# A change to a kernel

A Trainium2 kernel in Tile. Each change is traced through the code before it is run; then its result is given, and at the end why.

## The inputs

From the reference program:

~~~python
kernel_name = 'mk_adaln_d2_jaxref_r4_b434e5'
~~~

The reference program's inputs, by name, type and shape:

~~~text
L0_attn_hidden_states: float32 [4, 1024, 256]
L0_attn_Wq: float32 [256, 256]
L0_attn_Wk_down: float32 [64, 256]
L0_attn_Wv_down: float32 [64, 256]
L0_attn_q_to_latent: float32 [16, 16, 64]
L0_attn_v_up: float32 [16, 64, 16]
L0_attn_Wout: float32 [256, 256]
L0_ffn_Wr: float32 [256, 16]
L0_ffn_br: float32 [16]
L0_ffn_W1: float32 [16, 256, 256]
L0_ffn_b1: float32 [16, 256]
L0_ffn_g1: float32 [16, 256]
L0_ffn_be1: float32 [16, 256]
L0_ffn_W2: float32 [16, 256, 256]
L0_ffn_b2: float32 [16, 256]
L0_c: float32 [4, 256]
L0_wmod: float32 [256, 1536]
L1_attn_w_qkv: float32 [768, 256]
L1_attn_w_proj: float32 [256, 256]
L1_attn_b_proj: float32 [256]
L1_attn_w_dwc: float32 [256, 3]
L1_attn_b_dwc: float32 [256]
L1_ffn_router_w: float32 [256, 8]
L1_ffn_router_b: float32 [8]
L1_ffn_expert_w: float32 [8, 256, 256]
L1_ffn_expert_b: float32 [8, 256]
L1_c: float32 [4, 256]
L1_wmod: float32 [256, 1536]
~~~

## The kernel

This version passes the check below. Parts that the changes do not touch are left out, as marked.

~~~python
from contextlib import ExitStack
import concourse.bass as bass
import concourse.tile as tile
from concourse import mybir
from concourse.masks import make_identity
from concourse._compat import with_exitstack
F32 = mybir.dt.float32
I32 = mybir.dt.int32
AF = mybir.ActivationFunctionType
ALU = mybir.AluOpType
AX = mybir.AxisListType
PSUM = bass.MemoryType.PSUM
P = 128
B, N, C = 4, 1024, 256
NT = N // P
CC = C // P
H, D, L = 16, 16, 64
NG = 4
E0, E1 = 16, 8
# ... lines 20 to 26 stand in the diff
    def __init__(self):
        self.tasks, self.riders = [], []
        self.over = 0
    def step(self, pieces=1, rides=1):
        pieces -= self.over
        while pieces > 0 and self.tasks:
            done = next(self.tasks[0], None)
            if done is None:
                self.tasks.pop(0)
            else:
                pieces -= done
        self.over = max(-pieces, 0)
        for _ in range(rides):
            if self.riders and next(self.riders[0], self) is self:
                self.riders.pop(0)
    def finish_tasks(self):
        while self.tasks:
            self.step(rides=0)
    def drain(self):
        while self.tasks or self.riders:
            self.step()
def bcast(ap, axis, n):
    shape = list(ap.shape)
    shape.insert(axis, n)
    return ap.unsqueeze(axis).to_broadcast(shape)
def rsqrt(nc, pool, out, var, n, eps):
    half = pool.tile([P, n], F32, tag="rs_half", name="rs_half")
# ... lines 54 to 70 stand in the diff
    mv = work.tile([P, NT, 2], F32, tag="ln_mv", name="ln_mv")
    rstd = work.tile([P, NT], F32, tag="ln_rstd", name="ln_rstd")
    for t in range(NT):
        nc.vector.bn_stats(st[:, t, :], k.x[b][:, t, :])
        nc.vector.bn_aggr(mv[:, t, :], st[:, t, :])
# ... lines 76 to 80 left out
def layer_norm_T(k, b, hT, layer, psum, psum_tag):
    for _ in layer_norm_steps(k, b, hT, layer, psum, psum_tag):
        pass
def layer_norm_steps(k, b, hT, layer, psum, psum_tag):
    nc, pool = k.nc, k.work
    mv, rstd = k.statistics.pop((layer, b), None) or (yield from row_statistics(k, pool, b))
# ... lines 87 to 89 left out
    def normalised(q):
        if k.xn is not None:
# ... lines 92 to 94 left out
        for i in range(4):
            t = 4 * q + i
            if k.scalar_norm:
                nc.scalar.activation(
                    xn[:, i, :], k.x[b][:, t, :], AF.Identity,
                    bias=nmr[:, t : t + 1], scale=rstd[:, t : t + 1],
# ... lines 101 to 109 left out
    for q in range(2):
        for cc in range(CC):
            ps = psum.tile([P, 512], F32, tag=psum_tag, name="ps_lnT")
            for i in range(4):
                nc.tensor.transpose(
                    ps[:, i * P : (i + 1) * P], xn[:, i, cc * P : (cc + 1) * P], k.ident
                )
            scale = k.modT[layer][:, 2 + cc, b : b + 1]
            shift = k.modT[layer][:, cc, b : b + 1]
            dst = hT[:, cc, q * 512 : (q + 1) * 512]
            if cc == 0 and not k.scalar_norm:
                nc.vector.tensor_scalar(dst, ps, scale, shift, ALU.mult, ALU.add)
            else:
                nc.scalar.activation(dst, ps, AF.Identity, bias=shift, scale=scale)
# ... lines 124 to 126 left out
def setup_mod(k, layer, psum, tiles):
    nc = k.nc
    w, r, sign, mag = tiles
    pr = psum.tile([P, 512], F32, name="ps_rows")
    for cc in range(CC):
        for i in range(3):
            nc.tensor.matmul(
                pr[32 * i : 32 * i + 32, :], lhsT=k.sc[:, layer, cc], rhs=w[i][:, cc],
# ... lines 135 to 146 stand in the diff
            nc.vector.tensor_scalar(r[rows, scale], r[rows, scale], 1.0, None, ALU.add)
        if gate is not None:
            g = r[rows, gate]
            nc.vector.tensor_scalar(sign[rows], g, 0.0, 2.0, ALU.is_ge, ALU.mult)
            nc.vector.scalar_tensor_tensor(mag[rows], g, -1.0, g, ALU.mult, ALU.max)
            nc.vector.tensor_scalar(mag[rows], mag[rows], 0.25, None, ALU.max)
            nc.vector.scalar_tensor_tensor(g, sign[rows], -1.0, mag[rows], ALU.add, ALU.mult)
        nc.sync.dma_start(k.rows[layer][:, 16 * p : 16 * p + 512], r[rows])
SHIFT, SCALE, GATE = range(3)
def spread_rows(k, pool, layer, part, which, name, b0=0, nb=B):
    t = pool.tile([P, nb, C], F32, tag=name, name=name, bufs=1)
    lo = (3 * which + part) * C
    k.nc.sync.dma_start(t, bcast(k.rows[layer][b0 : b0 + nb, lo : lo + C], 0, P))
    return t
def add_gated(k, b, t, n, value, gate):
    nc = k.nc
    nc.gpsimd.tensor_tensor(value, value, bcast(gate, 1, n), ALU.mult)
    xs = k.x[b][:, t : t + n, :]
    nc.gpsimd.tensor_tensor(xs, xs, value, ALU.add)
# ... lines 166 to 180 left out
SUM_LO, SUM_HI = 2.0**-80, 2.0**40
def attention0(ctx, k, a, after_batch=lambda b: None):
    nc = k.nc
    k.scalar_norm = False
    wp = ctx.enter_context(k.tc.tile_pool(name="a0_w", bufs=1, reuse_waits="tile"))
# ... lines 186 to 196 left out
    hT = wp.tile([P, CC, N], F32, tag="hT", name="hT")
    vs[0] = wp.tile([P, NT, H, 32], F32, tag="v0", name="v0")
    k.work = work = ctx.enter_context(k.tc.tile_pool(name="a0_work", bufs=2, reuse_waits="tile"))
    ps_s = ctx.enter_context(k.tc.tile_pool(name="a0_ps_s", bufs=3, space=PSUM, reuse_waits="tile"))
    ps_o = ctx.enter_context(k.tc.tile_pool(name="a0_ps_o", bufs=1, space=PSUM, reuse_waits="tile"))
    ps_m = ctx.enter_context(k.tc.tile_pool(name="a0_ps_m", bufs=1, space=PSUM, reuse_waits="tile"))
    class Spread:
        early, turn = True, 0
        def tile(self, shape, dtype, tag=None, name=None):
            self.turn += 1
            if self.early and self.turn % 4:
                full = ps_s.tile([P, 2, 512], dtype, tag="s", name=name)[:, 0, :]
            else:
                full = ps_m.tile([P, 512], dtype, tag="m", name=name)
            size = 1
            for n in shape[1:]:
                size *= n
            full = full[: shape[0], :size]
            if len(shape) == 2:
                return full
            names = "abc"[: len(shape) - 1]
            return full.rearrange(
                f"p ({' '.join(names)}) -> p {' '.join(names)}", **dict(zip(names, shape[1:]))
            )
# ... lines 221 to 223 left out
    for dst, name in ((wkd, "wkd"), (q2l, "q2l"), (wvd, "wvd"), (vup, "vup"), (wq, "wq"), (wo, "wo")):
# ... lines 225 to 234 left out
    for cc in range(CC):
        ps = misc.tile([P, 2, C], F32, name="ps_wkv")
# ... lines 237 to 250 left out
    recs = k.recs
# ... lines 252 to 303 left out
        for ps in pair:
# ... lines 305 to 315 left out
    def finish(b, g, o, qc, po, onT):
        turned = work.tile([P, 16, 32], F32, tag="turned", name="turned")
        nc.vector.transpose(turned.rearrange("p n d -> p (n d)"), po)
        rec = recs[:, 8 * b + 4 * g + 2 * o + qc].rearrange("p i j -> p (i j)")
# ... lines 320 to 325 left out
    def project(b, onT):
        wg = work.tile([P, CC, C], F32, tag="wg", name="wg", bufs=1)
        nc.vector.tensor_tensor(wg, wo, bcast(gates.pop(b), 1, CC), ALU.mult)
        for t in range(0, NT, 2):
# ... lines 330 to 336 left out
            xs = k.x[b][:, t : t + 2, :]
# ... lines 338 to 342 left out
    around = k.around.tasks
    def sums():
        for b in range(B):
            on = ons[b % 2]
            for g in range(2):
                for o in range(2):
                    for qc, pieces in enumerate(SUMS):
# ... lines 350 to 360 left out
                        finish(b, g, o, qc, po, on)
            projects.append(project(b, on))
            around.append(projects[-1])
            after_batch(b)
    k.misc = misc
    around.append(prepare(0, 0))
    k.around.finish_tasks()
    setup_mod(k, 1, misc, mod)
    misc.early = False
    with k.tc.manual_schedule(engines={mybir.EngineType.Pool}):
        summing = sums()
        wanted = next(summing)
        for n, (b, g, o, u) in enumerate(units):
            if n == 8:
                k.clear_rows()
            if (o, u) == (0, 0):
                while (b, g) not in ready:
                    k.around.step(rides=0)
                coming = (b, 1) if g == 0 else (b + 1, 0)
                if coming[0] < B:
                    around.insert(0, prepare(*coming))
            while wanted is not None and wanted <= n - 2:
                wanted = next(summing, None)
            exps[b, g, o, u] = scores(b, g, o, u)
            k.around.step(2 if b in (1, 2) and n % 4 == 3 else 1)
        misc.early = True
        for _ in summing:
            pass
        while projects[-1] in around:
# ... lines 390 to 399 stand in the diff
    flag = pool.tile([1, 1], I32, tag="flag", name="flag")
    nc.gpsimd.memset(ones, 1.0)
    good = pool.tile([P, 1], F32, tag="good", name="good")
    nc.vector.tensor_reduce(good, k.good, AX.X, ALU.add)
    ps = psum.tile([1, 1], F32, tag="m", name="ps_good")
    nc.tensor.matmul(ps, lhsT=good, rhs=ones, start=True, stop=True)
    assert not k.fits
    whole = 3 * B * N * H + SORTS * P
    nc.vector.tensor_scalar(flag, ps, float(whole) - 0.5, None, ALU.is_lt)
# ... lines 409 to 412 left out
def attention0_general(ctx, k, a):
    nc = k.nc
    k.xn, k.scalar_norm = None, False
    wp = ctx.enter_context(k.tc.tile_pool(name="a0_w", bufs=1, reuse_waits="tile"))
    k.work = work = ctx.enter_context(k.tc.tile_pool(name="a0_work", bufs=2, reuse_waits="tile"))
    ps_s = ctx.enter_context(k.tc.tile_pool(name="a0_ps_s", bufs=2, space=PSUM, reuse_waits="tile"))
    ps_t = ctx.enter_context(k.tc.tile_pool(name="a0_ps_t", bufs=2, space=PSUM, reuse_waits="tile"))
    ps_o = ctx.enter_context(k.tc.tile_pool(name="a0_ps_o", bufs=2, space=PSUM, reuse_waits="tile"))
# ... lines 421 to 426 left out
    for dst, name in ((wkd, "wkd"), (q2l, "q2lp"), (wq, "wqp"), (wvd, "wvd"), (vup, "vup"), (wo, "wo")):
        nc.scalar.dma_start(dst, a[name])
    gate = spread_rows(k, wp, 0, GATE, 0, "gate_a0")
    wk = wp.tile([P, CC, NG * P], F32, tag="wk", name="wk")
    wv = wp.tile([P, CC, C], F32, tag="wv", name="wv")
    for cc in range(CC):
        ps = ps_o.tile([P, 512], F32, tag="o", name="ps_wk")
        nc.tensor.matmul(ps, lhsT=wkd[:, cc * P : (cc + 1) * P], rhs=q2l, start=True, stop=True)
        nc.vector.tensor_copy(wk[:, cc, :], ps)
        ps = ps_o.tile([P, 512], F32, tag="o", name="ps_wv")
# ... lines 437 to 461 left out
    def prepare(b, g):
        if g == 0:
            hT = batch["hT"] = work.tile([P, CC, N], F32, tag="hT", name="hT", bufs=1)
# ... lines 465 to 478 left out
        hT = batch["hT"]
# ... lines 480 to 482 left out
        for dst, w in ((qT, wq), (kT, wk)):
# ... lines 484 to 528 left out
    def attend(b, g, on):
# ... lines 530 to 555 left out
        for qc in range(2):
# ... lines 557 to 567 left out
            pt = ps_o.tile([P, 4, 4, 32], F32, tag="o", name="ps_oT")
# ... lines 569 to 572 left out
            rec = work.tile([P, 4, 4], F32, tag="rec", name="rec")
# ... lines 574 to 579 left out
    def project(b, on):
        for t in range(0, NT, 2):
            pt = ps_o.tile([P, 2, CC, P], F32, tag="o", name="ps_onT")
# ... lines 583 to 602 left out
    for n, (b, g) in enumerate(groups):
        if g == 0:
            on = work.tile([P, NT, C], F32, tag="on", name="on", bufs=1)
        coming = prepare(*groups[n + 1]) if n + 1 < len(groups) else iter(())
# ... lines 607 to 618 left out
    at = pool.tile([P, nt, ne], F32, tag=f"at_{name}", name=f"at_{name}")
# ... lines 620 to 633 left out
def route_logits(k, hT, wr, br, ne, work, logits):
    nc = k.nc
    ps = k.misc.tile([P, P], F32, tag="m", name="ps_route")
    for cc in range(CC):
# ... lines 638 to 642 left out
    turned = work.tile([P, P], F32, tag="turned", name="turned", bufs=1)
    nc.vector.tensor_copy(turned, ps)
    yield 1
    pt = k.misc.tile([P, 4, 32], F32, tag="m", name="ps_logits")
# ... lines 647 to 661 left out
PARTS = ((0, 1), (2,), (3,))
HB = 2
HT = HB * NT
# ... lines 665 to 674 left out
        self.tiles, self.most = held_tiles(k, nt * P * ns, ne), most_tiles(nt * P * ns, ne)
        self.before = pool.tile([P, P], F32, tag="before", name="before")
# ... lines 677 to 699 left out
        other.nt, other.tiles, other.most = nt, held_tiles(self.k, rows, self.ne), most_tiles(rows, self.ne)
# ... lines 701 to 710 left out
        ps = k.misc.tile([P, 2, nt, ne], F32, tag="m", name="ps_rank")
# ... lines 712 to 744 left out
        at = pool.tile([P, nt, ne], F32, tag="at_second", name="at")
# ... lines 746 to 796 left out
class Rows:
    def __init__(self, k, tiles, name):
        self.k, self.tiles = k, tiles
# ... lines 800 to 804 left out
    def part(self, tiles):
        return self.ap[tiles[0] * P : (tiles[-1] + 1) * P, :].rearrange("(t p) c -> p t c", p=P)
    def load(self, dst, tiles):
        i = self.k.nc.sync.dma_start(dst, self.part(tiles)).ins
# ... lines 809 to 814 left out
def routed_rows(k, work, b, statistics, scale, shift, wr, br, ne, logits, scalar):
    nc = k.nc
    mv, rstd = statistics
    if scalar:
        nc.vector.scalar_tensor_tensor(mv[:, :, 0], mv[:, :, 0], -1.0, rstd, ALU.mult, ALU.mult)
    def normalised(q):
        h = work.tile([P, 4, C], F32, tag="h", name="h")
        for i in range(4):
            t = 4 * q + i
            if scalar:
                k.pin(nc.scalar.activation(
                    h[:, i], k.x[b][:, t], AF.Identity, bias=mv[:, t, 0:1], scale=rstd[:, t : t + 1]
                ))
                continue
            k.pin(nc.vector.scalar_tensor_tensor(
                h[:, i], k.x[b][:, t], mv[:, t, 0:1], scale, ALU.subtract, ALU.mult
            ))
            nc.vector.scalar_tensor_tensor(
                h[:, i], h[:, i], rstd[:, t : t + 1], shift, ALU.mult, ALU.add
            )
            if i % 2:
# ... lines 836 to 841 stand in the diff
        nc.sync.dma_start(k.rows_in[b].part(range(4 * q, 4 * q + 4)), h)
        return h
    h = yield from normalised(0)
    for q in range(2):
        hT = work.tile([P, CC, 512], F32, tag="hT", name="hT", bufs=1)
        for cc in range(CC):
            ps = k.misc.tile([P, 512], F32, tag="m", name="ps_lnT")
            for i in range(4):
# ... lines 850 to 856 stand in the diff
                yield 1
        yield from route_logits(k, hT, wr, br, ne, work, logits[:, 4 * q : 4 * q + 4])
class Experts0:
    def __init__(self, k, a):
        self.k, self.a = k, a
# ... lines 862 to 865 left out
        keep = self.keep = self.kept.enter_context(
            k.tc.tile_pool(name="f0_keep", bufs=2, reuse_waits="tile")
        )
        rt = self.rt = self.routing.enter_context(
            k.tc.tile_pool(name="f0_route", bufs=1, reuse_waits="tile")
        )
        self.work = self.routing.enter_context(
            k.tc.tile_pool(name="f0_rows", bufs=2, reuse_waits="tile")
        )
        self.wr, self.br = load_router(k, rt, a["wr"], a["br"], E0)
        self.g1 = rt.tile([E0, C], F32, tag="g1", name="g1")
        self.be1 = rt.tile([E0, C], F32, tag="be1", name="be1")
        nc.sync.dma_start(self.g1, a["g1"])
        nc.sync.dma_start(self.be1, a["be1"])
        self.sorting = Sorting(k, rt, E0, 2, HT)
    def rows(self, b, scalar):
        k, rt = self.k, self.rt
        hf, i = divmod(b, HB)
        if i == 0:
            self.scale, self.shift = (
# ... lines 886 to 889 left out
        statistics = yield from row_statistics(k, self.work, b)
# ... lines 891 to 894 left out
    def sort(self, hf):
        k, rt, keep, sorting, logits = self.k, self.rt, self.keep, self.sorting, self.logits
# ... lines 897 to 910 left out
        pt = k.misc.tile([P, 2, CC, sorting.tiles], F32, tag="m", name="ps_gain")
# ... lines 912 to 920 left out
        part = keep.tile([P, 2, HT], F32, tag="part", name="part")
# ... lines 922 to 932 left out
    def send(self, hf, index):
# ... lines 934 to 939 left out
        coming = [fetch(0), fetch(2)]
# ... lines 941 to 948 left out
    def run(self, early):
# ... lines 950 to 952 left out
        with k.tc.using_default_side("right"):
            wp = stack.enter_context(k.tc.tile_pool(name="f0_w", bufs=1, reuse_waits="tile"))
# ... lines 955 to 971 left out
        def fetch(hf, tiles):
            xss = []
            for i in range(0, len(tiles), 2):
                xs = rows.pop(0)
# ... lines 976 to 980 left out
        def arrive(tiles, xss):
            xTs = []
            for i, xs in zip(range(0, len(tiles), 2), xss):
# ... lines 984 to 992 left out
                xT = work.tile([P, 2, CC, P], F32, tag="xT", name="xT", bufs=3)
# ... lines 994 to 1036 left out
        def turned(hf, tiles, at, h):
            gain = self.state[hf][2]
            n = len(tiles)
            acts = []
            for i in range(0, n, 2):
                m = min(2, n - i)
                pt = ps_t.tile([P, 2, CC, P], F32, tag="t", name="ps_hT")
                for j in range(m):
                    for cc in range(CC):
                        tr = nc.tensor.transpose(
                            pt[:, j, cc], h[:, i + j, cc * P : (cc + 1) * P], k.ident
                        )
                        if j == cc == 0:
                            k.pin(tr)
                act = work.tile([P, 2, CC, P], F32, tag="act", name="act")
                for j in range(m):
                    for cc in range(CC):
                        t = tiles[i + j]
                        o = nc.scalar.activation(
                            act[:, j, cc], pt[:, j, cc], AF.Gelu,
                            bias=gain[:, 1, cc, t : t + 1], scale=gain[:, 0, cc, t : t + 1],
                        )
                        if j == cc == 0:
                            k.pin(o)
                acts.append(act)
            return acts
        def output(hf, tiles, at, acts):
            n = len(tiles)
            for i in range(0, n, 2):
                m = min(2, n - i)
                po = ps_o.tile([P, 2, C], F32, tag="o", name="ps_y")
                for j in range(m):
                    for cc in range(CC):
                        mm = nc.tensor.matmul(
                            po[:, j], lhsT=acts[i // 2][:, j, cc], rhs=w2[:, cc, bass.ds(at[i + j], C)],
                            start=cc == 0, stop=cc == CC - 1,
                        )
                        if j == cc == 0:
                            k.pin(mm)
# ... lines 1076 to 1081 left out
                nc.sync.dma_start(k.results0[hf].part(tiles[i : i + m]), y[:, :m])
                k.around.step(rides=1 + i // 2)
        if not early:
            k.around.tasks += [self.rows(0, True), self.rows(1, True), self.sort(0)]
            k.around.drain()
            k.around.tasks += [self.rows(2, True), self.rows(3, True), self.sort(1)]
            k.around.drain()
        groups = [
            (hf, list(range(g, min(g + GT, sorting.tiles))))
            for hf in range(B // HB)
            for g in range(0, sorting.tiles, GT)
        ]
        most = len(groups) // (B // HB)
        def second_half():
            k.around.drain()
            self.routing.close()
            self.back = self.kept.enter_context(
# ... lines 1099 to 1111 stand in the diff
        waiting = []
# ... lines 1113 to 1122 stand in the diff
                second_half()
            if n + 2 < len(groups):
                coming.append(fetch(*groups[n + 2]))
            normalised(*now)
            waiting.append((hf, *now[:3]))
            if last:
                output(*last[:3], acts)
            if n == most + 1:
# ... lines 1131 to 1137 stand in the diff
        k.awaited = self.combine(1)
        k.around.tasks.append(k.awaited)
        stack.close()
    def next_statistics(self, b):
        self.k.statistics[1, b] = yield from row_statistics(self.k, self.back, b)
    def combine(self, hf):
        k, work = self.k, self.back
        nc = k.nc
        index, _, _, part = self.state[hf]
        coming = []
        def fetch(n):
            ys = work.tile([P, 2, C], F32, tag="ys", name="ys", bufs=7)
            coming.append(ys)
            for s in range(2):
                self.sorting.gather(ys[:, s], k.results0[hf], index[:, s, n : n + 1])
# ... lines 1153 to 1155 left out
        for n in range(HT):
# ... lines 1157 to 1159 left out
            ys = coming.pop(0)
            k.pin(nc.scalar.activation(
                out[:, j], ys[:, 0], AF.Identity, scale=part[:, 0, n : n + 1]
            ))
            k.pin(nc.vector.scalar_tensor_tensor(
                out[:, j], ys[:, 1], part[:, 1, n : n + 1], out[:, j], ALU.mult, ALU.add
            ))
            if j == 3:
                b, t = HB * hf + n // NT, n % NT - 3
                xs = k.x[b][:, t : t + 4]
# ... lines 1170 to 1177 left out
def attention1(ctx, k, a, after_batch=lambda b: None):
    nc = k.nc
    k.xn, k.scalar_norm = None, True
    wp = ctx.enter_context(k.tc.tile_pool(name="a1_w", bufs=1, reuse_waits="tile"))
    k.work = work = ctx.enter_context(k.tc.tile_pool(name="a1_work", bufs=2, reuse_waits="tile"))
    ps_p = ctx.enter_context(k.tc.tile_pool(name="a1_ps_p", bufs=3, space=PSUM, reuse_waits="tile"))
    ps_m = ctx.enter_context(k.tc.tile_pool(name="a1_ps_m", bufs=3, space=PSUM, reuse_waits="tile"))
    ps_k = ctx.enter_context(k.tc.tile_pool(name="a1_ps_k", bufs=1, space=PSUM, reuse_waits="tile"))
    HC = H // CC
# ... lines 1187 to 1196 left out
    gate = spread_rows(k, wp, 1, GATE, 0, "gate_a1")
    nc.vector.tensor_scalar(dw[:, :, 1], dw[:, :, 1], 1.0, None, ALU.add)
    same = wp.tile([P, P], F32, tag="same", name="same")
    nc.gpsimd.memset(same, 1.0)
    nc.gpsimd.affine_select(
        out=same, in_=same, compare_op=ALU.is_ge, fill=0.0,
        base=0, pattern=[[-D, P // D], [0, D]], channel_multiplier=1,
    )
    nc.gpsimd.affine_select(
        out=same, in_=same, compare_op=ALU.is_ge, fill=0.0,
        base=D - 1, pattern=[[D, P // D], [0, D]], channel_multiplier=-1,
# ... lines 1208 to 1214 stand in the diff
        nc.scalar.activation(r, ps, AF.Relu)
        nc.scalar.activation(out, r, AF.Square, bias=eps)
        nc.vector.scalar_tensor_tensor(out, r, 1e-6, out, ALU.add, ALU.mult)
    def front(b):
        hT = work.tile([P, CC, N], F32, tag="hT", name="hT")
        yield from layer_norm_steps(k, b, hT, 1, ps_m, "m")
# ... lines 1221 to 1228 left out
        for t in range(NT):
            ps = ps_p.tile([P, 512], F32, tag="p", name="ps_k")
            for cc in range(CC):
                k.anchor = nc.tensor.matmul(
                    ps, lhsT=hT[:, cc, t * P : (t + 1) * P], rhs=wqkv[:, cc, C:],
# ... lines 1234 to 1238 left out
            total = recs[:, 0, b, t]
            nc.vector.tensor_reduce(total, k3.rearrange("p (h d) -> p h d", d=D), AX.X, ALU.add)
            v = work.tile([P, H, D + 1], F32, tag="v", name="v", bufs=3)
# ... lines 1242 to 1247 left out
            if len(waiting) > 2:
                product(*waiting.pop(0))
            yield
        qT = qTs[b] = work.tile([P, CC, N], F32, tag="qT", name="qT")
        for cc in range(CC):
            for q in range(2):
# ... lines 1254 to 1261 left out
                if waiting:
                    product(*waiting.pop(0))
# ... lines 1264 to 1274 left out
    def back(b):
# ... lines 1276 to 1282 left out
        for cc in range(CC):
            nc.gpsimd.memset(o[:, cc, 0:1], 0.0)
            nc.gpsimd.memset(o[:, cc, N + 1 : N + 2], 0.0)
        for q in range(2):
            on = work.tile([P, 4, C], F32, tag="on", name="on")
# ... lines 1288 to 1303 left out
            for cc in range(CC):
                pt = ps_m.tile([P, 512], F32, tag="m", name="ps_oT")
# ... lines 1306 to 1310 left out
            xs = k.x[b][:, 4 * q : 4 * q + 4, :]
            nc.vector.tensor_tensor(xs, xs, bcast(bg, 1, 4), ALU.add)
            yield
        for cc in range(CC):
            nc.scalar.activation(
                y[:, cc], o[:, cc, 1 : N + 1], AF.Identity, bias=db[:, cc, :], scale=dw[:, cc, 1:2]
# ... lines 1317 to 1322 left out
        for t in range(0, NT, 2):
            pt = ps_m.tile([P, 2, C], F32, tag="m", name="ps_pr")
            for i in range(2):
                for cc in range(CC):
                    k.anchor = nc.tensor.matmul(
                        pt[:, i, :], lhsT=y[:, cc, (t + i) * P : (t + i + 1) * P],
                        rhs=wg[:, cc, :], start=cc == 0, stop=cc == CC - 1,
                    ).ins
            xs = k.x[b][:, t : t + 2, :]
            nc.vector.tensor_tensor(xs, xs, pt, ALU.add)
            yield
    k.misc = ps_m
    for b in range(B + 1):
        while b == HB and k.awaited in k.around.tasks:
            k.around.step()
        todo = ([front(b)] if b < B else []) + ([back(b - 1)] if b else [])
        pace = (6, 8, 6, 6, 12)[b]
        n = 0
        while todo:
            todo = [g for g in todo if next(g, k) is not k]
            n += pace
            k.around.step(n // 6)
# ... lines 1345 to 1354 stand in the diff
    wp = ctx.enter_context(k.tc.tile_pool(name="a1_w", bufs=1, reuse_waits="tile"))
    k.work = work = ctx.enter_context(k.tc.tile_pool(name="a1_work", bufs=2, reuse_waits="tile"))
    ps_m = ctx.enter_context(k.tc.tile_pool(name="a1_ps_m", bufs=5, space=PSUM, reuse_waits="tile"))
    ps_k = ctx.enter_context(k.tc.tile_pool(name="a1_ps_k", bufs=1, space=PSUM, reuse_waits="tile"))
    wqkv = wp.tile([P, CC, 3 * C], F32, tag="wqkv", name="wqkv")
# ... lines 1360 to 1368 left out
    gate = spread_rows(k, wp, 1, GATE, 0, "gate_a1")
# ... lines 1370 to 1372 left out
    same = wp.tile([P, P], F32, tag="same", name="same")
    nc.gpsimd.memset(same, 1.0)
    nc.gpsimd.affine_select(
        out=same, in_=same, compare_op=ALU.is_ge, fill=0.0,
        base=0, pattern=[[-D, P // D], [0, D]], channel_multiplier=1,
    )
    nc.gpsimd.affine_select(
        out=same, in_=same, compare_op=ALU.is_ge, fill=0.0,
# ... lines 1381 to 1384 left out
    for b in range(B):
        hT = work.tile([P, CC, N], F32, tag="hT", name="hT")
# ... lines 1387 to 1428 left out
        for cc in range(CC):
# ... lines 1430 to 1443 left out
        for q in range(2):
# ... lines 1445 to 1449 left out
            for cc in range(CC):
                pt = ps_m.tile([P, 512], F32, tag="m", name="ps_qT")
# ... lines 1452 to 1457 left out
        for cc in range(CC):
# ... lines 1459 to 1461 left out
            for q in range(2):
                pt = ps_m.tile([P, 512], F32, tag="m", name="ps_o")
                nc.tensor.matmul(
                    pt, lhsT=kv[:, cc, :], rhs=qT[:, cc, q * 512 : (q + 1) * 512],
# ... lines 1466 to 1469 left out
            nc.scalar.activation(
                y, o[:, 1 : N + 1], AF.Identity, bias=db[:, cc, :], scale=dw[:, cc, 1:2]
# ... lines 1472 to 1474 left out
        for t in range(0, NT, 2):
            pt = ps_m.tile([P, 2, C], F32, tag="m", name="ps_pr")
            for i in range(2):
                for cc in range(CC):
                    nc.tensor.matmul(
                        pt[:, i, :], lhsT=conv[:, cc, (t + i) * P : (t + i + 1) * P],
# ... lines 1481 to 1483 left out
            nc.vector.tensor_tensor(y, pt, bcast(bpr, 1, 2), ALU.add)
            add_gated(k, b, t, 2, y, gate[:, b])
class Experts1:
    def __init__(self, k, a, out):
# ... lines 1488 to 1491 left out
        with k.tc.using_default_side("right"):
            keep = self.keep = self.stack.enter_context(
                k.tc.tile_pool(name="f1_keep", bufs=1, reuse_waits="tile")
            )
            rt = self.rt = self.stack.enter_context(
                k.tc.tile_pool(name="f1_route", bufs=1, reuse_waits="tile")
            )
# ... lines 1499 to 1504 stand in the diff
        self.sortings = [whole if len(p) > 1 else fewer for p in PARTS]
        self.sent = set()
    def load_weights(self):
        k, a, nc = self.k, self.a, self.k.nc
        with k.tc.using_default_side("left"):
            wp = self.stack.enter_context(k.tc.tile_pool(name="f1_w", bufs=1, reuse_waits="tile"))
# ... lines 1511 to 1514 left out
        self.gate = spread_rows(k, wp, 1, GATE, 1, "gate_f1")
    def tasks_after(self, b):
        tasks = [self.rows(b)]
        for p, part in enumerate(PARTS):
            if b == part[-1]:
                tasks.append(self.sort(p))
        return tasks
    def rows(self, b):
        k, rt = self.k, self.rt
        part = next(p for p in PARTS if b in p)
# ... lines 1525 to 1537 stand in the diff
        k, rt, keep, sorting, logits = self.k, self.rt, self.keep, self.sortings[p], self.logits
        nc = k.nc
        nt = sorting.nt
        first, _, rtotal = softmax_parts(k, logits, rt)
        sel = rt.tile([P, 1, nt, E1], F32, tag="sel", name="sel")
        nc.vector.tensor_copy(sel[:, 0], first)
        part = keep.tile([P, nt], F32, tag=f"part{p}", name="part")
        nc.vector.tensor_copy(part, rtotal)
        yield 1
        index = keep.tile([P, 1, nt], I32, tag=f"index{p}", name="index")
        offset = keep.tile([1, sorting.tiles], I32, tag=f"offset{p}", name="offset")
        yield from sorting.sort(sel, rt, index, offset)
        k.around.riders.append(self.send(p, index))
        self.state[p] = index, offset, part
    def send(self, p, index):
        k = self.k
        pairs = [(b, t) for b in PARTS[p] for t in range(0, NT, 2)]
        def fetch(b, t):
            hs = self.work.tile([P, 2, C], F32, tag="hs", name="hs", bufs=4)
            k.nc.gpsimd.dma_start(hs, k.rows_in[b].part([t, t + 1]))
            return hs
        coming = [fetch(*pair) for pair in pairs[:2]]
        for i in range(len(pairs)):
            hs = coming.pop(0)
            if i + 2 < len(pairs):
                coming.append(fetch(*pairs[i + 2]))
# ... lines 1564 to 1567 left out
    def run(self, early):
        k = self.k
        nc = k.nc
        work = self.back = self.stack.enter_context(
            k.tc.tile_pool(name="f1_work", bufs=2, reuse_waits="tile")
        )
# ... lines 1574 to 1580 left out
        pairs = [
            (p, list(range(g, min(g + 2, s.tiles))))
            for p, s in enumerate(self.sortings)
            for g in range(0, s.tiles, 2)
        ]
        coming = []
        def fetch(n):
            for p, tiles in pairs[n + len(coming) : n + 5]:
                if p not in self.sent:
                    break
                xs = work.tile([P, 2, C], F32, tag="xs", name="xs", bufs=6)
                k.sorted1[p].load(xs[:, : len(tiles)], tiles)
                coming.append(xs)
        def tiles_of(p, tiles, xs):
            n = len(tiles)
            at = self.sortings[p].offsets(
                self.state[p][1], tiles, [mybir.EngineType.PE, mybir.EngineType.DVE]
            )
            ps = ps_x.tile([P, 2, CC, P], F32, tag="m", name="ps_xT")
            for j in range(n):
# ... lines 1601 to 1607 stand in the diff
                for cc in range(CC):
                    k.anchor = nc.tensor.matmul(
                        po[:, j], lhsT=xT[:, j, cc], rhs=self.we[:, cc, bass.ds(at[j], C)],
                        start=cc == 0, stop=cc == CC - 1,
                    ).ins
# ... lines 1613 to 1618 stand in the diff
            if p not in self.sent and before is not None:
                next(before, None)
                before = None
            while p not in self.sent:
                k.around.step(1, 2)
            fetch(n)
            now = tiles_of(p, tiles, coming.pop(0))
            next(now)
            if before is not None:
                next(before, None)
            before = now
# ... lines 1630 to 1635 stand in the diff
            k.around.step(2, 2)
        k.around.drain()
        self.stack.close()
        return again
    def combine(self, p):
        k, work = self.k, self.back
        nc = k.nc
        index, _, part = self.state[p]
        most = self.sortings[p].nt
        def fetch(n):
            ys = work.tile([P, C], F32, tag="ys", name="ys", bufs=6)
            self.sortings[p].gather(ys, k.results1[p], index[:, 0, n : n + 1])
            return ys
        coming = []
        for n in range(4):
            coming.append(fetch(n))
# ... lines 1652 to 1674 stand in the diff
    nc = tc.nc
    k = Ctx()
# ... lines 1677 to 1682 stand in the diff
    k.recs = keep.tile([P, 8 * B, 4, 4], F32, tag="recs", name="recs")
    k.ident = keep.tile([P, P], F32, tag="ident", name="ident")
    make_identity(nc, k.ident)
    k.falling = keep.tile([P, E0], F32, tag="falling", name="falling")
    nc.gpsimd.iota(
# ... lines 1688 to 1690 left out
    c = keep.tile([P, 2, CC, B], F32, tag="c", name="c")
    k.sc = keep.tile([P, 2, CC, 32], F32, tag="sc", name="sc")
    nc.gpsimd.memset(k.sc, 0.0)
    zero = keep.tile([P, C], F32, tag="zero", name="zero")
# ... lines 1695 to 1697 left out
    def load_c():
        for layer in range(2):
            nc.sync.dma_start(c[:, layer], a[f"c{layer}"])
        nc.scalar.activation(k.sc[:, :, :, :B], c, AF.Silu)
    def load_rest():
        for b in range(1, B):
            load_x(b)
    def clear_rows():
# ... lines 1706 to 1709 left out
        for buffer, p in zip(k.results1, PARTS):
# ... lines 1711 to 1721 left out
    def stages(first, second, early):
        for buffer in k.sorted0 + k.sorted1:
            buffer.writers.clear()
        k.around, k.statistics, k.xn, k.anchor = Around(), {}, None, None
# ... lines 1726 to 1740 left out
        with ExitStack() as s, tc.using_default_side("right"):
            if not early:
                with tc.tile_pool(name="f0_ps_end", bufs=2, space=PSUM, reuse_waits="tile") as k.misc:
                    k.around.drain()
# ... lines 1745 to 1813 left out
~~~

## The check

Each version is built for the chip and then run in the instruction-level simulator with its race detector on. The run must end, and the outputs must be finite and agree with the reference within bounds. A version can fail by a data race, a semaphore race, a deadlock, NaN or inf, wrong values, a read of memory that it has not written, or a refusal by the build. The simulator fills memory that was never written with NaN and refuses most reads of bytes that still belong to an earlier tile. Tile gives a tile its slot at its first write; tiles of one tag take their slots in the order in which the code first writes them, while other ready work may be reordered; a deadlock over slots is found when the kernel is built.

## Change 1, to the kernel above

~~~diff
--- before.py
+++ after.py
@@ -20,7 +20,8 @@
 LN_EPS = 1e-5
 NEG = -1.0e30
 LOWEST = -3.0e38
-RSQRT_SEED = float(0x5F3759DF - (1 << 31))
+RSQRT_SEED = float(0x5F3759DF - (1 << 22) - (1 << 31))
+CUBIC = 1.5**0.5
 class Ctx:
     pass
 class Around:
@@ -54,17 +55,17 @@
     seed = pool.tile([P, n], I32, tag="rs_seed", name="rs_seed")
     a = pool.tile([P, n], F32, tag="rs_a", name="rs_a")
     y = pool.tile([P, n], F32, tag="rs_y", name="rs_y")
-    nc.vector.tensor_scalar(half, var, eps, None, ALU.add)
+    nc.vector.tensor_scalar(half, var, eps, 0.5, ALU.add, ALU.mult)
     nc.vector.tensor_scalar(seed, half.bitcast(I32), 1, None, ALU.logical_shift_right)
     nc.vector.tensor_scalar(seed, seed, -1.0, RSQRT_SEED, ALU.mult, ALU.add)
-    nc.vector.tensor_scalar(half, half, 0.5, None, ALU.mult)
     src = seed.bitcast(F32)
-    for step in range(3):
-        nc.vector.tensor_tensor(a, src, src, ALU.mult)
-        nc.vector.tensor_tensor(a, a, half, ALU.mult)
-        dst = out if step == 2 else y
-        nc.vector.scalar_tensor_tensor(dst, a, -1.5, src, ALU.add, ALU.mult)
-        src = y
+    nc.vector.tensor_tensor(a, src, src, ALU.mult)
+    nc.vector.scalar_tensor_tensor(a, a, CUBIC, half, ALU.mult, ALU.mult)
+    nc.vector.scalar_tensor_tensor(a, a, -5.0 / 3.0 * CUBIC, a, ALU.add, ALU.mult)
+    nc.vector.scalar_tensor_tensor(y, a, 1.25 * CUBIC * CUBIC, src, ALU.add, ALU.mult)
+    nc.vector.tensor_tensor(a, y, y, ALU.mult)
+    nc.vector.tensor_tensor(a, a, half, ALU.mult)
+    nc.vector.scalar_tensor_tensor(out, a, -1.5, y, ALU.add, ALU.mult)
 def row_statistics(k, work, b):
     nc = k.nc
     st = work.tile([P, NT, 6], F32, tag="ln_st", name="ln_st")
@@ -135,12 +136,19 @@
                 start=cc == 0, stop=cc == CC - 1,
             )
     nc.vector.tensor_copy(r[:96], pr[:96])
-    pt = psum.tile([P, 4, 32], F32, name="ps_modT")
-    for j in range(4):
-        nc.tensor.transpose(pt[:, j], r[:32, j * P : (j + 1) * P], k.ident[:32, :32])
-    m = k.modT[layer]
-    nc.vector.tensor_copy(m[:, :2], pt[:, :2, :B])
-    nc.vector.tensor_scalar(m[:, 2:], pt[:, 2:, :B], 1.0, None, ALU.add)
+    for m, (shift, scale) in ((k.modT[layer], ((0, 0), (0, C))), (k.modF, ((32, C), (64, 0)))):
+        if m is k.modF and layer == 0:
+            continue
+        for i, (p, c) in enumerate((shift, scale)):
+            pt = psum.tile([P, CC, 32], F32, name="ps_modT")
+            for cc in range(CC):
+                nc.tensor.transpose(
+                    pt[:, cc], r[p : p + 32, c + cc * P : c + (cc + 1) * P],
+                    k.ident[p : p + 32, p : p + 32],
+                )
+            nc.vector.tensor_scalar(
+                m[:, CC * i : CC * i + CC], pt[:, :, :B], float(i), None, ALU.add
+            )
     for p, scale, gate in ((0, slice(C, 2 * C), None), (32, None, slice(0, C)), (64, slice(0, C), slice(C, 2 * C))):
         rows = slice(p, p + B)
         if scale is not None:
@@ -390,10 +398,17 @@
             k.around.step(rides=2)
 def count_within(k, good, recs, low, high, count):
     nc = k.nc
-    nc.vector.tensor_scalar(good, recs, low, None, ALU.is_ge)
+    k.pin(nc.vector.tensor_scalar(good, recs, low, None, ALU.is_ge))
     nc.vector.tensor_scalar(recs, recs, high, None, ALU.is_le)
     nc.vector.tensor_tensor(good, good, recs, ALU.mult)
     nc.vector.tensor_reduce(count, good, AX.X, ALU.add)
+def count_sums(k, pool):
+    recs = [k.recs.rearrange("p n i j -> p (n i j)")]
+    recs += [k.recs1[:, i].rearrange("p b t h -> p (b t h)") for i in range(2)]
+    inverse = 1.0 / SUM_HI, 1.0 / SUM_LO
+    for i, (rec, (low, high)) in enumerate(zip(recs, (inverse, (SUM_LO, SUM_HI), inverse))):
+        good = pool.tile([P, 8 * B * H], F32, tag="xs", name="good", bufs=6)
+        count_within(k, good, rec, low, high, k.good[:, i : i + 1])
 def out_of_bounds(k, pool, psum):
     nc = k.nc
     ones = pool.tile([P, 1], F32, tag="ones", name="ones")
@@ -836,6 +851,7 @@
                 yield 1
         if scalar:
             yield 0.5
+        if scalar and scale is not None:
             nc.vector.tensor_tensor(h, h, bcast(scale, 1, 4), ALU.mult)
             nc.vector.tensor_tensor(h, h, bcast(shift, 1, 4), ALU.add)
             yield 1
@@ -850,7 +866,13 @@
                 nc.tensor.transpose(
                     ps[:, i * P : (i + 1) * P], h[:, i, cc * P : (cc + 1) * P], k.ident
                 )
-            nc.scalar.copy(hT[:, cc], ps)
+            if scale is None:
+                nc.scalar.activation(
+                    hT[:, cc], ps, AF.Identity,
+                    bias=k.modF[:, cc, b : b + 1], scale=k.modF[:, 2 + cc, b : b + 1],
+                )
+            else:
+                nc.scalar.copy(hT[:, cc], ps)
             if q == 0 and cc == CC - 1:
                 h = yield from normalised(1)
             else:
@@ -1099,13 +1121,8 @@
                 k.tc.tile_pool(name="f0_back", bufs=2, reuse_waits="tile")
             )
             self.gate = spread_rows(k, self.back, 0, GATE, 1, "gate_f0")
-            if early:
-                good = self.back.tile([P, 4, C], F32, tag="out", name="good")
-                count_within(
-                    k, good.rearrange("p t c -> p (t c)")[:, : 8 * B * 16],
-                    k.recs.rearrange("p n i j -> p (n i j)"),
-                    1.0 / SUM_HI, 1.0 / SUM_LO, k.good[:, 0:1],
-                )
+        if early:
+            k.around.step(3)
         load_weights(w1, b1, "1")
         coming = [fetch(*groups[n]) for n in range(2)]
         load_weights(w2, b2, "2")
@@ -1113,10 +1130,13 @@
         xTs = arrive(groups[0][1], coming.pop(0))
         for n, (hf, tiles) in enumerate(groups):
             last = waiting.pop(0) if len(waiting) > 1 else None
-            if last:
+            if last and n > 2:
                 acts = turned(*last)
             now = hidden(hf, tiles, xTs)
-            k.around.step()
+            if last and n == 2:
+                acts = turned(*last)
+            if n != 1:
+                k.around.step()
             if n + 1 < len(groups):
                 xTs = arrive(groups[n + 1][1], coming.pop(0))
             if n + 2 == most:
@@ -1131,7 +1151,8 @@
                 k.around.tasks.append(self.combine(0))
                 if early:
                     k.around.tasks += [self.next_statistics(b) for b in range(HB)]
-            k.around.step(2 if last else 4)
+            if last:
+                k.around.step(2)
         for last in waiting:
             output(*last[:3], turned(*last))
         k.around.finish_tasks()
@@ -1208,7 +1229,7 @@
     )
     same = same.rearrange("p (h d) -> p h d", d=D)
     kvs, qTs = {}, {}
-    recs = wp.tile([P, 2, B, NT, H], F32, tag="recs", name="recs")
+    recs = k.recs1
     eps = wp.tile([P, 1], F32, tag="eps", name="eps")
     nc.gpsimd.memset(eps, 1e-6)
     def cube(out, ps, r):
@@ -1345,10 +1366,6 @@
             n %= 6
         if b:
             after_batch(b - 1)
-    recs = recs.rearrange("p i b t h -> p i (b t h)")
-    for i, low, high in ((0, SUM_LO, SUM_HI), (1, 1.0 / SUM_HI, 1.0 / SUM_LO)):
-        good = work.tile([P, B * NT * H], F32, tag="on", name="good")
-        count_within(k, good, recs[:, i], low, high, k.good[:, 1 + i : 2 + i])
 def attention1_general(ctx, k, a):
     nc = k.nc
     k.xn, k.scalar_norm = None, False
@@ -1499,6 +1516,7 @@
             self.work = self.stack.enter_context(
                 k.tc.tile_pool(name="f1_rows", bufs=2, reuse_waits="tile")
             )
+        k.recs1 = keep.tile([P, 2, B, NT, H], F32, tag="recs", name="recs")
         self.wr, self.br = load_router(k, rt, a["rw"], a["rb"], E1)
         whole = Sorting(k, rt, E1, 1, NT * len(PARTS[0]))
         fewer = whole.of_fewer(rt, NT)
@@ -1525,13 +1543,15 @@
         i = b - part[0]
         if i == 0:
             self.logits = rt.tile([P, NT * len(part), E1], F32, tag="logits", name="logits")
-        scale, shift = (
-            spread_rows(k, rt, 1, which, 1, name, b, 1)
-            for which, name in ((SCALE, "scale_f1"), (SHIFT, "shift_f1"))
-        )
+        scale = shift = None
+        if len(part) > 1:
+            scale, shift = (
+                spread_rows(k, rt, 1, which, 1, name, b, 1)[:, 0]
+                for which, name in ((SCALE, "scale_f1"), (SHIFT, "shift_f1"))
+            )
         statistics = yield from row_statistics(k, self.work, b)
         yield from routed_rows(
-            k, self.work, b, statistics, scale[:, 0], shift[:, 0],
+            k, self.work, b, statistics, scale, shift,
             self.wr, self.br, E1, self.logits[:, i * NT : (i + 1) * NT], True,
         )
     def sort(self, p):
@@ -1601,7 +1621,15 @@
                 for cc in range(CC):
                     nc.tensor.transpose(ps[:, j, cc], xs[:, j, cc * P : (cc + 1) * P], k.ident)
             xT = work.tile([P, 2, CC, P], F32, tag="xT", name="xT", bufs=3)
-            nc.scalar.copy(xT[:, :n], ps[:, :n])
+            b = PARTS[p][0] if len(PARTS[p]) == 1 else None
+            if b is None:
+                nc.scalar.copy(xT[:, :n], ps[:, :n])
+            else:
+                for cc in range(CC):
+                    nc.scalar.activation(
+                        xT[:, :n, cc], ps[:, :n, cc], AF.Identity,
+                        bias=k.modF[:, cc, b : b + 1], scale=k.modF[:, 2 + cc, b : b + 1],
+                    )
             yield
             po = ps_o.tile([P, 2, C], F32, tag="o", name="ps_y")
             for j in range(n):
@@ -1613,6 +1641,8 @@
             y = work.tile([P, 2, C], F32, tag="y", name="y", bufs=3)
             for j in range(n):
                 nc.vector.tensor_tensor(y[:, j], po[:, j], self.be[:, bass.ds(at[j], C)], ALU.add)
+            if b is not None:
+                nc.vector.tensor_tensor(y[:, :n], y[:, :n], bcast(self.gate[:, b], 1, n), ALU.mult)
             nc.sync.dma_start(k.results1[p].part(tiles), y[:, :n])
         again, before = None, None
         for n, (p, tiles) in enumerate(pairs):
@@ -1630,6 +1660,8 @@
             if n + 1 == len(pairs) or pairs[n + 1][0] != p:
                 next(before, None)
                 before = None
+                if early and p + 2 == len(PARTS):
+                    count_sums(k, work)
                 if early and p + 1 == len(PARTS):
                     again = out_of_bounds(k, work, ps_x)
                 k.around.tasks.append(self.combine(p))
@@ -1652,23 +1684,28 @@
             yield 0.5
         for n in range(most):
             j = n % 2
-            if j == 0:
-                y = work.tile([P, 2, C], F32, tag="out", name="out")
-            k.pin(nc.scalar.activation(
-                y[:, j], coming.pop(0), AF.Identity, scale=part[:, n : n + 1]
-            ))
+            b, t = PARTS[p][n // NT], n % NT
+            ys = coming.pop(0)
+            if len(PARTS[p]) == 1:
+                xs = k.x[b][:, t]
+                k.pin(nc.vector.scalar_tensor_tensor(
+                    xs, ys, part[:, n : n + 1], xs, ALU.mult, ALU.add
+                ))
+            else:
+                if j == 0:
+                    y = work.tile([P, 2, C], F32, tag="out", name="out")
+                k.pin(nc.scalar.activation(y[:, j], ys, AF.Identity, scale=part[:, n : n + 1]))
             if n + 4 < most:
                 coming.append(fetch(n + 4))
-            if j == 1:
-                b, t = PARTS[p][n // NT], n % NT - 1
-                xs = k.x[b][:, t : t + 2]
+            if j == 1 and len(PARTS[p]) > 1:
+                xs = k.x[b][:, t - 1 : t + 1]
                 nc.vector.tensor_tensor(y, y, bcast(self.gate[:, b], 1, 2), ALU.mult)
                 nc.vector.tensor_tensor(xs, xs, y, ALU.add)
-                if t % 4 == 2:
-                    nc.sync.dma_start(
-                        self.out[b, (t - 2) * P : (t + 2) * P, :].rearrange("(t p) c -> p t c", p=P),
-                        k.x[b][:, t - 2 : t + 2, :],
-                    )
+            if t % 4 == 3:
+                nc.sync.dma_start(
+                    self.out[b, (t - 3) * P : (t + 1) * P, :].rearrange("(t p) c -> p t c", p=P),
+                    k.x[b][:, t - 3 : t + 1, :],
+                )
             yield 1
 @with_exitstack
 def two_layers(ctx: ExitStack, tc: tile.TileContext, a: dict, out: bass.AP):
@@ -1677,6 +1714,7 @@
     k.tc, k.nc, k.pin = tc, nc, tc.keep_in_program_order
     keep = ctx.enter_context(tc.tile_pool(name="keep", bufs=1, reuse_waits="tile"))
     k.modT = [keep.tile([P, 4, B], F32, tag=f"modT{i}", name=f"modT{i}") for i in range(2)]
+    k.modF = keep.tile([P, 4, B], F32, tag="modF", name="modF")
     k.rows = [tc.dram_tile((B, 6 * C), F32, name=f"rows{i}") for i in range(2)]
     k.x = [keep.tile([P, NT, C], F32, tag=f"x{b}", name=f"x{b}") for b in range(B)]
     k.good = keep.tile([P, 3 + SORTS], F32, tag="good", name="good")
~~~

### Trace

1. The diff, hunk by hunk.
- Constants: `RSQRT_SEED` lowered by `1 << 22`; new `CUBIC`.
- `rsqrt`: `half` is halved before the seed; one cubic step and one Newton step replace three Newton steps.
- `setup_mod`: two PSUM tiles `[P, CC, 32]` per target; layer 1 also fills `k.modF` from `r` partitions 32 and 64.
- `count_within` pins its first op; new `count_sums` takes tiles of tag `xs`, `bufs=6`.
- `routed_rows`: with `scale is None`, the modulation moves to the evacuation into `hT`.
- `Experts0.run`: count removed; `step` calls and `turned` moved.
- `attention1`: `recs = k.recs1`; counts removed.
- `Experts1.__init__`: `k.recs1` in `f1_keep`.
- `rows`: `spread_rows` only for part (0, 1).
- `tiles_of`: `modF` on `xT`, gate on `y`, for single batches.
- `run`: `count_sums` called at p = 1.
- `combine`: direct update of `k.x`; new store condition.
- `two_layers`: `modF` `[P, 4, B]` in `keep`.

2. `rsqrt`. Is the seed unchanged? Halving v lowers its bits by 2^23, the shifted value by 2^22. The new seed is (K − 2^22 − 2^31) − (s − 2^22) = K − s − 2^31, the old value. As int32 it is negative, so `src` = −y0. With t = v·y0² and c² = 1.5: `a` = c·t/2; the next line gives (c·t/2 − 5c/3)(c·t/2) = 0.375t² − 1.25t; adding 1.25·1.5 = 1.875 gives the polynomial 15/8 − 5t/4 + 3t²/8, equal to 1 at t = 1. So `y` ≈ −1/√v. The last line, (t/2 − 1.5)·y, multiplies two negatives: positive, as after the three old steps (−, +, −, + counted from the seed). A seed error of a few percent cubes to about 1e-4 and squares to about 1e-8. Sign and accuracy hold.

3. `setup_mod`, offsets. The matmuls put `w[i]` on partitions 32i; the store `k.rows[layer][:, 16 * p : 16 * p + 512]` puts p = 0, 32, 64 at columns 0, 512, 1024. `spread_rows` with `lo = (3 * which + part) * C` places the second shift at 768 = 512 + 256, so (32, C), and the second scale at 1024, so (64, 0). Both match the tuple. `float(i)` adds 0 to the shift, 1 to the scale. The transposes read `r` before the in-place `+ 1.0` in program order, a write-after-read that Tile tracks, so the 1 is not added twice. `modT` gets the same values as before: columns 0..255 to `m[:, 0:2]`, 256..511 plus 1 to `m[:, 2:4]`.

4. Are the new transposes legal? Input and `k.ident[p : p + 32, p : p + 32]` both start at partition p in {0, 32, 64}, and that diagonal block is an identity. The Trainium skill (TensorE: Matmul & The Clock Gate) has the row tile follow the operands' start partition, at 0/32/64/96. The Trainium skill (PSUM — Partial Sum Buffer) warns that different row tiles writing one bank at once collide. `pt` is allocated inside the `i` loop, so one tile sees one p. `Spread` turns: T (`pr`), T+1..T+4. Three in four go to `ps_s` (3 slots), one to `ps_m`; a slot's reuse follows the vector read of the earlier tile, which follows that tile's transposes. Each tile is read right after its writes, so no slot cycle forms. `r[:96]` is written by the copy, covering every partition read.

5. Who writes `modF` before its first read? `setup_mod(k, 1, misc, mod)` in `attention0`; the reads are in `Experts1`, later, and `keep` outlives both, also for the general pass. The layer-0 call skips it through `continue`.

6. Single batches, b = 2 and 3, traced end to end. `normalised` with `scalar` true stores the unmodulated `h` to `k.rows_in[b]`. The routing path applies `bias=k.modF[:, cc, b]`, `scale=k.modF[:, 2 + cc, b]` on transposed data, channels on partitions, the indexing `modT` uses. `tiles_of` applies the same to `xT[:, :n, cc]` once; rows of part p = 1, 2 all belong to one batch. `y` = (po + be)·gate, and `combine` adds ys·part to x: the old product reordered. Padding rows now carry the shift, finite if `xs` is; gathers go by `index`. `Experts0.rows` passes its own scale (call left out), so `scale is not None` keeps its path. One yield of 1 per `normalised` is dropped, which only shifts pacing.

7. `combine` stores. Old: j = 1, t = n % 8 − 1, store at t % 4 = 2, so n % 8 = 3 and 7, tiles 0..3 and 4..7. New: t = 3 stores tiles 0..3, t = 7 tiles 4..7, after the update of the same trip. For p = 0, n = 15: b = 1, `t - 1 : t + 1` = 6:8, as before. `y` is allocated only when `len(PARTS[p]) > 1` and read only there.

8. `count_sums` and tag `xs`: a slot deadlock? `good` is `[P, 512]` fp32, 2 KiB, equal to `[P, 2, C]`. `fetch(n)` fills `coming` to at most 5 (pairs n..n+4); one is popped and transposed at `next(now)`. At the last pair of p = 1, up to 4 tiles of p = 2 are held with readers later in the program. That leaves 2 of 6 slots, whose tiles have their readers already issued. Good 0 and 1 take those; good 2 takes a slot freed by good 0's `tensor_reduce`, earlier on the vector engine. The next `fetch` needs a fifth slot, released by a `good` whose readers wait on no later work. Never more than 6 live; `bufs=6` agrees with the other use.

9. Are the counted buffers complete? `k.recs` is 8·4·16 = 512 wide in `keep`; `k.recs1[:, i]` is 4·8·16 = 512, b, t, h contiguous. `Experts1.run` follows `attention1`, and `f1_keep` closes only at `self.stack.close()`. Bounds: index 0 inverse into `k.good[:, 0]`, `recs1[:, 0]` (SUM_LO, SUM_HI) into column 1, `recs1[:, 1]` inverse into column 2, as before. The count runs at p = 1, `out_of_bounds` at p = 2, both under `early`. That `Experts1` is constructed before `attention1` reads `k.recs1` lies in left-out lines.

10. `Experts0.run` reorder. n = 0, 1: `last` is None (waiting has 0, then 1 entries). n = 2: `turned` runs after `hidden`, before `output`. n ≥ 3: as before. Steps before `fetch`: 3 new. Steps in n = 0, 1: old 1 + 4 + 1 + 4 = 10, new 1. `second_half` drains all tasks and riders at `n + 2 == most`, before the fetch of group `most`, so second-half data is sent regardless of pacing. Whether the tasks stepped before `load_weights` have `k.misc` set, and the slot counts of `hidden`, are left out.

11. Space. `recs` moves 4 KiB from `a1_w` to `f1_keep` and lives longer; `modF` adds 64 bytes; the total cannot be formed.

12. Weighing. No printed line gives a certain fault. Possible but unseen: space for `recs1`, then pacing in `Experts0`. The riskiest new access is the row-tile transposes at partitions 32 and 64, closed by `pt = psum.tile(...)` inside the `i` loop; next is `good` on tag `xs`, closed by the bound `n + 5` against `bufs=6`. The version is expected to pass.

Verdict before the run: it passes the check (chance of passing: 77 in 100).

### Result

The version passed the check. It also gave the right result on a Trainium2 chip.

## Why change 1 passed

A near version failed with a data race:

~~~text
PsumBankConflict: PSUM bank conflict (core 0): PE WRITE(ps_modT_351) and the earlier PE WRITE(ps_modT_351) both use PSUM bank 4, partitions 0-31, and nothing orders them: the earlier instruction is PE instruction #68 and engine PE is only synchronized with PE instructions through #60. PSUM collision: two Tensor Engine matmuls from different row tiles (stationary operands at SBUF partitions 32 and 64, tiling mode 32x128) write the same PSUM bank quadrant (partitions 0-127 and 0-127) without ordering. The PE array runs different row tiles of one tiling mode concurrently; on trn2 this is NRT error 1004 (PSUM_COLLISION) at 4 or more fp32 columns per matmul and silently wrong sums at 1-2 columns. [cut]
~~~

From that version to this one:

~~~diff
--- before.py
+++ after.py
@@ -140,13 +140,14 @@
         if m is k.modF and layer == 0:
             continue
-        pt = psum.tile([P, 4, 32], F32, name="ps_modT")
         for i, (p, c) in enumerate((shift, scale)):
+            pt = psum.tile([P, CC, 32], F32, name="ps_modT")
             for cc in range(CC):
                 nc.tensor.transpose(
-                    pt[:, CC * i + cc], r[p : p + 32, c + cc * P : c + (cc + 1) * P],
+                    pt[:, cc], r[p : p + 32, c + cc * P : c + (cc + 1) * P],
                     k.ident[p : p + 32, p : p + 32],
                 )
-        nc.vector.tensor_copy(m[:, :2], pt[:, :2, :B])
-        nc.vector.tensor_scalar(m[:, 2:], pt[:, 2:, :B], 1.0, None, ALU.add)
+            nc.vector.tensor_scalar(
+                m[:, CC * i : CC * i + CC], pt[:, :, :B], float(i), None, ALU.add
+            )
     for p, scale, gate in ((0, slice(C, 2 * C), None), (32, None, slice(0, C)), (64, slice(0, C), slice(C, 2 * C))):
         rows = slice(p, p + B)
~~~

The tightest place is the new `k.modF` path in `setup_mod`. Its tuple `((32, C), (64, 0))` makes TensorE transpose `r[p : p + 32, ...]` from partition 32 for the shift and from partition 64 for the scale: two different row tiles, both writing PSUM partitions 0 to 127.

The deciding rule is stated by the message and by the Trainium skill (PSUM — Partial Sum Buffer), which agree: TensorE writes from different row tiles of one tiling mode into one bank and quadrant collide unless ordered, and queue order is not enough.

The near version allocated `pt = psum.tile([P, 4, 32], F32, name="ps_modT")` outside the `i` loop, so `pt[:, CC * i + cc]` put both row tiles into one tile, 4 × 32 × 4 = 512 bytes per partition, inside one 2 KiB bank. The message matches: both writes name `ps_modT_351`, bank 4, "stationary operands at SBUF partitions 32 and 64". Each transpose writes 32 fp32 columns, above the 4 at which the message gives error 1004; that version on a chip: not run.

Here `pt = psum.tile([P, CC, 32], ...)` stands inside the `i` loop, so each tile sees one `p`, and two live tiles occupy different banks. The earlier kernel's single `[P, 4, 32]` tile was safe because all four transposes read `r[:32, ...]`, one row tile.

The trace in hindsight. The forecast was right. Step 4 decided it: "`pt` is allocated inside the `i` loop, so one tile sees one p", the exact line the near version lacked, and step 12 ranked it the riskiest access. Steps 5, 6, 9 and 10 rested partly on left-out lines: `modF` for the general pass, the call in `Experts0.rows`, the construction of `Experts1` before `attention1`, and `k.misc` at the new `k.around.step(3)`. The pass settles these for the paths that ran, the space doubt of step 11 on `k.recs1`, and the slot count for `good` on tag `xs` in step 8, since the build found no deadlock.

To carry over. When a change adds TensorE transposes or matmuls of one tiling mode whose operands start at different SBUF partitions (0, 32, 64, 96), check that each start partition writes its own PSUM tile or bank, or that the writes are ordered, since a shared tile can put two row tiles into one bank.
